# A change to a kernel

A Trainium2 kernel in raw Bass. Each change is traced through the code before it is run; then its result is given, and at the end why.

## The inputs

From the reference program:

~~~python
kernel_name = 'mk_cond_seq_d2_seqx_r8_a44a9b'
~~~

The reference program's inputs, by name, type and shape:

~~~text
x: float32 [16, 128, 128]
cond_1024: float32 [16, 128]
mask_BxS_bk1: bool [16, 128]
L0_cond_norm1_w: float32 [128]
L0_cond_film1_w: float32 [128, 256]
L0_cond_film1_b: float32 [256]
L0_cond_q_w: float32 [128, 128]
L0_cond_q_b: float32 [128]
L0_cond_k_w: float32 [128, 128]
L0_cond_k_b: float32 [128]
L0_cond_v_w: float32 [128, 128]
L0_cond_v_b: float32 [128]
L0_cond_proj_w: float32 [128, 128]
L0_cond_proj_b: float32 [128]
L0_cond_norm2_w: float32 [128]
L0_cond_film2_w: float32 [128, 256]
L0_cond_film2_b: float32 [256]
L0_cond_mlp_w1: float32 [128, 512]
L0_cond_mlp_b1: float32 [512]
L0_cond_mlp_w2: float32 [512, 128]
L0_cond_mlp_b2: float32 [128]
L1_cond_qkv_w: float32 [384, 128]
L1_cond_qkv_b: float32 [384]
L1_cond_proj_w: float32 [128, 128]
L1_cond_proj_b: float32 [128]
L1_cond_fc1_w: float32 [512, 128]
L1_cond_fc1_b: float32 [512]
L1_cond_fc2_w: float32 [128, 512]
L1_cond_fc2_b: float32 [128]
L1_cond_ada_w: float32 [768, 128]
L1_cond_ada_b: float32 [768]
~~~

## The kernel

This version passes the check below. Parts that the changes do not touch are left out, as marked.

~~~python
from contextlib import ExitStack
import concourse.bass as bass
from concourse import mybir
F32 = mybir.dt.float32
F32R = mybir.dt.float32r
BF16 = mybir.dt.bfloat16
I32 = mybir.dt.int32
ALU = mybir.AluOpType
ACT = mybir.ActivationFunctionType
AX = mybir.AxisListType
B, N, C = 16, 128, 128
H, HD = 16, 8
F = 4 * C
FC = F // C
G = 4
EPS = 1e-6
MASKED = -1e9
MASK_ROW, MAX_ROW = 1, 2
TILE, STEP = 32, 4
LEAD = 7
S_BANK = (0, 1, 0, 4)
T_BANK = (2, 5, 2, 3)
UP_BANK = (5, 2, 3, 0, 1) + (4, 2, 3, 0, 1) * 3
DOWN_BANK = (5, 7)
_W = [("cond", B), ("film1", 2 * C), ("film2", 2 * C), ("cols0", 16), ("qt", C), ("kt", C), ("vt", C),
      ("proj", C), ("x_end", 0), ("mlp1", F), ("mlp2", F), ("m_end", 0), ("ada", 6 * C),
      ("cols1", 16), ("q1", C), ("k1", C), ("v1", C), ("proj1", C), ("fc1", F), ("fc2", F)]
W_AT, _n = {}, 0
for _name, _size in _W:
    W_AT[_name] = _n
    _n += _size
W_ALL = _n
_R = [("proj_b", C), ("mlp_b2", C), ("proj1_b", C), ("fc2_b", C), ("gate_b", 2 * C)]
# ... lines 34 to 37 left out
R_ALL = _n
def build(nc, x, weights, rows, mask, gates, out):
    with ExitStack() as ctx:
        def sb(name, shape, dt=F32):
            return ctx.enter_context(nc.sbuf_tensor(name, shape, dt))
        def sem(name):
            return ctx.enter_context(nc.semaphore(name))
        W = sb("W", [128, W_ALL])
        R = sb("R", [128, R_ALL])
        xs = sb("xs", [N, B, C])
# ... lines 48 to 61 left out
        hT = [sb(f"hT{u}", [C, G, N]) for u in range(2)]
        scale = sb("scale", [C, 4, B])
        shift = sb("shift", [C, 4, B])
# ... lines 65 to 67 left out
        v0 = [flat[:, 1024 + 520 * u:1024 + 520 * u + 516].rearrange("p (g c) -> p g c", g=G) for u in range(2)]
        folded = flat[:, 2064:2064 + 2 * C + 3]
        wvp, key_row, key_mat, query_key, query_bias = (folded[:, a:b] for a, b in (
            (0, C + 1), (C, C + 1), (C + 1, 2 * C + 1), (2 * C + 1, 2 * C + 2), (2 * C + 2, 2 * C + 3)))
# ... lines 72 to 77 left out
        bias_a = sb("bias_a", [N, C])
# ... lines 79 to 94 left out
        aug_rows = nc.dram_tensor("aug_rows", (3, B, N), F32, kind="Internal").ap()
# ... lines 96 to 101 left out
        vx = [sb(f"vx{u}", [N, G, 8 * 64]) for u in range(2)]
# ... lines 103 to 109 left out
        attn = [sb(f"attn{u}", [N, C]) for u in range(2)]
        gated = [sb(f"gated{u}", [N, C]) for u in range(2)]
        ps = ctx.enter_context(nc.psum_tensor("ps", [128, 8, 512], F32))
        def bank(i):
            return ps[:, i, :].rearrange("p (g n) -> p g n", g=G)
        def w(name, size=C, at=0):
            a = W_AT[name] + at
            return W[:, a:a + size]
        def row(name, size=C, at=0):
            a = R_AT[name] + at
            return R[:, a:a + size]
        def col(name, j):
            return w(name, 1, j)
        COL = {"q_b": 0, "k_b": 1, "v_b": 2, "n1": 3, "n2": 4, "film1": 5, "film2": 7, "mlp_b1": 9}
        COL1 = {"ada": 0, "v_b": 6, "fc1": 7, "q_b": 11, "k_b": 12}
        names = """x_in0 x_in1 x_in2 x_in3 w_film w_attn0 w_ada w_mlp0 w_block1 rows_in mask_in mask_rin gate_out gate_in y_out
            ident_ok half_ok spare_ok stats_ok fold_mm fold_ok qcol_ok a_xa a_true a_first a_TA a_sq0 a_ms0 a_sq a_ms a_xd a_hd film_mm film_one film_ok silu_e silu_one silu_ok
            ada_mm ada_ok gate_ok  wvp_mm wvp_ok bias_ok bcol_ok pbias_ok zero_ok pad_zero aug_ok aug_out aug_in maskb_ok c_vinit
            a_pow a_xn a_xb a_T a_h a_Q a_K a_V a_qT a_kT a_v a_S a_max a_exp a_PT a_pT a_PV a_rden a_res
            b_pow b_xn b_xb b_T b_h b_M1 b_gelu b_M2 b_res
            c_pow c_xb c_gp c_xc c_Tx c_h c_Q c_K c_V c_q c_k c_v c_qs c_ks c_vh
# ... lines 131 to 133 left out
        PER_GROUP = 2 * G + 2
        def stats_end(k, g):
            n = G * k + g
            return PER_GROUP * (n - 1)
        K_BANK = (7, 6, 6, 6)
        V_BANK = (4, 6, 6, 6)
        block = ctx.enter_context(nc.Block())
        @block.sync
        def _(sp):
            for g in range(2):
                sp.dma_start(xs[:, G * g:G * g + G], x[:, G * g:G * g + G]).then_inc(s[f"x_in{g}"], 16)
            sp.dma_start(R[:, :], rows.partition_broadcast(128)).then_inc(s["rows_in"], 16)
            for g in range(2, 4):
                sp.dma_start(xs[:, G * g:G * g + G], x[:, G * g:G * g + G]).then_inc(s[f"x_in{g}"], 16)
            for n, (a, b) in enumerate((("ada", "q1"), ("mlp1", "m_end"), ("q1", None))):
                a, b = W_AT[a], W_AT[b] if b else W_ALL
                sp.dma_start(W[:, a:b], weights[:, a:b]).then_inc(s[("w_ada", "w_mlp0", "w_block1")[n]], 16)
            sp.dma_start(mask_i, mask.rearrange("b n -> (b n)").partition_broadcast(128)).then_inc(s["mask_in"], 16)
            zeros = gate[:, B // 2:B].rearrange("n b g c -> n (b g c)")
            sp.wait_ge(s["zero_ok"], 1)
            for to in (q_pad, k_pad):
                sp.dma_start(to[:].rearrange("p t b n -> p t (b n)"), zeros.unsqueeze(1).broadcast_to((128, 4, B * N)))\
                    .then_inc(s["pad_zero"], 16)
            for to in vx:
                sp.dma_start(to[:].rearrange("n b z -> n (b z)"), zeros).then_inc(s["pad_zero"], 16)
            sp.wait_ge(s["pad_zero"], 64)
            sp.wait_ge(s["aug_ok"], 3)
            sp.dma_start(aug_rows.rearrange("k b n -> b k n"), aug[:]).then_inc(s["aug_out"], 16)
            sp.wait_ge(s["aug_out"], 16)
            for k, (to, at) in enumerate(((q_pad, MASK_ROW), (k_pad, MASK_ROW), (k_pad, MAX_ROW))):
                sp.dma_start(to[at:128:TILE].rearrange("r t b n -> r t (b n)"),
                             aug_rows[k].rearrange("b n -> (b n)").partition_broadcast(4).unsqueeze(1)
                             .broadcast_to((4, 4, B * N))).then_inc(s["aug_in"], 16)
            sp.wait_ge(s["gate_ok"], 1)
            sp.dma_start(gates, gate_rows[:].rearrange("b g c -> b (g c)")).then_inc(s["gate_out"], 16)
            sp.wait_ge(s["gate_out"], 16)
            sp.wait_ge(s["maskb_ok"], 1)
            sp.dma_start(gate[:], gates.rearrange("b f -> (b f)").partition_broadcast(128)).then_inc(s["gate_in"], 16)
            def spread(to, of, g, signal):
                sp.dma_start(to[0:128:STEP, :, G * g:G * g + G], of[:]).then_inc(s[signal], 16)
            def spread_q(g):
                sp.wait_ge(s["c_q"], g + 1)
                spread(q_pad, q_sb, g, "c_qs")
            def spread_k(g):
                sp.wait_ge(s["c_k"], g + 1)
                spread(k_pad, k_sb, g, "c_ks")
            def shift(b):
                sp.wait_ge(s["c_nm"], b + 1)
                sp.dma_start(q_pad[MAX_ROW:128:TILE, :, b], nmT[b % 2][:]).then_inc(s["c_nms" + "01"[b % 2]], 16)
            spread_q(0)
            spread_k(0)
            for b in range(B):
                if b and b % G == 0 and b // G + 1 < B // G:
                    spread_q(b // G + 1)
                if b % G == 1 and b // G + 1 < B // G:
                    spread_k(b // G + 1)
                shift(b)
                if b == 0:
                    spread_q(1)
            for n, (b, size) in enumerate(((0, G), (G, G), (2 * G, G), (3 * G, 2), (B - 2, 1), (B - 1, 1))):
                sp.wait_ge(s["d_res"], n + 1)
                sp.dma_start(out[:, b:b + size], xs[:, b:b + size]).then_inc(s["y_out"], 16)
            sp.wait_ge(s["y_out"], 6 * 16)
        @block.tensor
        def _(pe):
            mm = nc.tensor.matmul
            def transposes(dst, src, signal):
                for j in range(G):
                    ins = nc.tensor.transpose(dst[:, j], src[:, j], ident[:])
                ins.then_inc(signal, 1)
            def warm(n):
                for _ in range(n):
                    mm(ps[:, 3, 0:N], ident[:], ident[:], start=True, stop=True, skip_group_check=True)
            def a_first_norm():
                for j in range(G):
                    pe.wait_ge(s[("a_xn", "a_xd")[j % 2]], j // 2 + 1)
                    ins = nc.tensor.transpose(bank(0 if j < 2 else 4)[:, j], xn[0][:, j], ident[:])
                    if j % 2:
                        ins.then_inc(s[("a_TA", "a_T")[j // 2]], 1)
            def a_first_query():
                pe.wait_ge(s["fold_ok"], 1)
                for half in range(2):
                    pe.wait_ge(s[("a_hd", "a_h")[half]], 1)
                    ins = mm(ps[:, 1, 2 * N * half:2 * N * half + 2 * N], key_mat, hT[0][:, 2 * half:2 * half + 2],
                             start=True, stop=True, skip_group_check=True)
                ins.then_inc(s["a_Q"], 1)
            def a_norm(g):
                pe.wait_ge(s["a_xn"], g + 2)
                transposes(bank(0), xn[g % 2], s["a_T"])
            def a_query(g):
                pe.wait_ge(s["a_h"], g + 1)
                pe.wait_ge(s["a_qT"], g)
                mm(ps[:, 1, :], key_mat, hT[g % 2][:], start=True, stop=True).then_inc(s["a_Q"], 1)
            def a_value(g):
                pe.wait_ge(s["wvp_ok"], 1)
                if g:
                    pe.wait_ge(s["a_v"], g)
                for j in range(G):
                    to = ps[:, 3, 129 * j:129 * j + 129] if j < 3 else ps[:, 2, 0:129]
                    ins = mm(to, hT[g % 2][:, j], wvp, start=True, stop=True, skip_group_check=True)
                ins.then_inc(s["a_V"], 1)
            def a_scores(g):
                u = g % 2
                pe.wait_ge(s["a_qT"], g + 1)
                for j in range(G):
                    ins = mm(bank(4 + 3 * u)[:, j], qT[u][:, j], hT[u][:, j], start=True, stop=True, skip_group_check=True)
                ins.then_inc(s["a_S"], 1)
                pe.wait_ge(s["a_v"], g + 1)
            def a_turn(g):
                pe.wait_ge(s["a_exp"], G * (g + 1))
                transposes(bank(5), p0[g % 2], s["a_PT"])
            def a_weighted(g):
                pe.wait_ge(s["a_pT"], g + 1)
                if g:
                    pe.wait_ge(s["a_res"], G * g)
                for j in range(G):
                    ins = mm(bank(6)[:, j], pT0[g % 2][:, j], v0[g % 2][:, j, 0:C], start=True, stop=True, skip_group_check=True)
                ins.then_inc(s["a_PV"], 1)
            def m_norm(p, g, t_bank):
                pe.wait_ge(s[p + "xn"], g + 1)
                if g:
                    pe.wait_ge(s[p + "h"], g)
                transposes(bank(t_bank), xn[g % 2], s[p + "T"])
            def b_up(g, fs=range(FC)):
                for f in fs:
                    if f == 0:
                        pe.wait_ge(s["b_h"], g + 1)
                    if g:
                        pe.wait_ge(s["b_gelu"], FC * (g - 1) + f + 1)
                    mm(ps[:, f, :], w("mlp1", C, C * f), hT[g % 2][:], start=True, stop=True).then_inc(s["b_M1"], 1)
            def b_down(g, js=range(G)):
                pe.wait_ge(s["b_gelu"], FC * (g + 1))
                if g:
                    pe.wait_ge(s["b_res"], g)
                for j in js:
                    for f in range(FC):
                        ins = mm(bank(5)[:, j], hid[g % 2][:, f, j], w("mlp2", C, C * f),
                                 start=(f == 0), stop=(f == FC - 1), skip_group_check=True)
                    if j == G - 1:
                        ins.then_inc(s["b_M2"], 1)
# ... lines 274 to 292 left out
            def d_last(j, o_bank):
                pe.wait_ge(s["d_w2"], j - 1)
                for f in range(FC):
                    ins = mm(bank(o_bank)[:, j], hid[1][:, f, j], hc[j % 2][:, f], start=(f == 0), stop=(f == FC - 1),
                             skip_group_check=True)
                ins.then_inc(s["d_M2"], 1)
            def turn_x(b):
                pe.wait_ge(s["c_xc"], b + 1)
                if b < LEAD + 1:
                    dst = ps[:, 6, N * (b % G):N * (b % G) + N]
                else:
                    dst = ps[:, 7, 2 * N:3 * N]
                nc.tensor.transpose(dst, xc[b % 4][:], ident[:]).then_inc(s["c_Tx"], 1)
            def project_q(g):
                pe.wait_ge(s["c_h"], G * (g + 1))
                mm(ps[:, 6, :], w("q1"), hc[g % 2][:], start=True, stop=True).then_inc(s["c_Q"], 1)
            def project_k(g):
                mm(ps[:, K_BANK[g], :], w("k1"), hc[g % 2][:], start=True, stop=True).then_inc(s["c_K"], 1)
            def project_v(g):
                for j in range(G):
                    ins = mm(bank(V_BANK[g])[:, j], hc[g % 2][:, j], w("v1"), start=True, stop=True,
                             skip_group_check=True)
                ins.then_inc(s["c_V"], 1)
            def second_value(half):
                if half:
                    pe.wait_ge(s["c_vh"], 1)
                for j in (2 * half, 2 * half + 1):
                    mm(ps[:, 7, N * (j % 2):N * (j % 2) + N], hc[1][:, j], w("v1"), start=True, stop=True,
                       skip_group_check=True)
            def heads(held, moved, b, r, t, to):
                some = slice(TILE * r, TILE * r + TILE)
                return mm(bank(to)[:, t], held[some, t, b], moved[some, t, b], start=True, stop=True, skip_group_check=True)
            def score(b, r, t, to):
                return heads(q_pad, k_pad, b, r, t, to)
            def score_t(b, r, t, to):
                return heads(k_pad, q_pad, b, r, t, to)
            def whole_scores(b):
                for t in range(4):
                    for r in range(4):
                        ins = score(b, r, t, r)
                        if t == 3 and r % 2:
                            ins.then_inc(s["c_S"], 1)
            def whole_scores_t(b):
                for t in range(4):
                    for r in range(4):
                        ins = score_t(b, r, t, r)
                        if t == 3 and r > 1:
                            ins.then_inc(s["c_T"], 1)
# ... lines 341 to 349 left out
            def shifted(b):
                pe.wait_ge(s["c_nms" + "01"[b % 2]], 16 * (b // 2 + 1))
# ... lines 352 to 360 left out
            def second_slot(b):
                if b == 2:
                    pe.wait_ge(s["c_v"], 1)
                    pe.wait_ge(s["b_res"], 4)
                pe.wait_ge(s["c_max"], 4 * b + 1)
                pe.wait_ge(s["c_exp"], 4 * (b - 2) + 1)
                slot(b, 1)
            def turn_maxima(b):
                pe.wait_ge(s["c_max"], 4 * b + 4)
                nc.tensor.transpose(ps[0:16, 6 if b else 7, 3 * N:4 * N], nm[b % 2][:], ident[:]).then_inc(s["c_NT"], 1)
# ... lines 371 to 379 left out
            def back_a(b):
                pe.wait_ge(s["c_oT"], 2 * b + 2)
                if b:
                    pe.wait_ge(s["c_on"], b)
                for e in range(2):
                    ins = nc.tensor.transpose(ps[:, 6, 128 * e:128 * e + 128], oT[b % 2][:, e], ident[:])
                ins.then_inc(s["c_T2"], 1)
            def back_b(b):
                pe.wait_ge(s["c_on"], b + 1)
                if b > 1:
                    pe.wait_ge(s["c_at"], b - 1)
                nc.tensor.transpose(ps[:, 7, N:2 * N], on[b % 2][:].rearrange("n h d -> n (h d)"), ident[:]).then_inc(s["c_T3"], 1)
            def back_c(b):
                pe.wait_ge(s["c_onT"], b + 1)
                mm(ps[:, 7, 0:C], onT[b % 2][:], w("proj1"), start=True, stop=True).then_inc(s["c_pr"], 1)
# ... lines 395 to 432 left out
            warm(10)
            pe.wait_ge(s["w_film"], 16)
            for j in range(4):
                ins = mm(ps[:, 7, B * j:B * j + B], w(("film1", "film2")[j // 2], C, C * (j % 2)), w("cond", B),
                         start=(j == 0), stop=True, skip_group_check=True)
            ins.then_inc(s["film_mm"], 1)
            warm(6)
            pe.wait_ge(s["w_attn0"], 16)
            pe.wait_ge(s["qcol_ok"], 1)
            at = 2 * N
# ... lines 443 to 447 left out
            a_first_norm()
            mm(ps[:, 5, 0:C], w("vt"), w("proj"), start=True, stop=True, skip_group_check=True).then_inc(s["wvp_mm"], 1)
            pe.wait_ge(s["bcol_ok"], 1)
            pe.wait_ge(s["fold_ok"], 1)
            mm(ps[:, 6, 0:C], bcol[:], w("proj"), start=True, stop=True, skip_group_check=True).then_inc(s["wvp_mm"], 1)
            a_first_query()
            pe.wait_ge(s["a_xa"], 1)
            a_norm(1)
            a_value(0)
            a_scores(0)
            for g in range(3):
                a_query(g + 1)
                a_value(g + 1)
                if g < 2:
                    a_norm(g + 2)
                if g == 0:
                    pe.wait_ge(s["bias_ok"], 1)
                a_turn(g)
                if g == 2:
                    m_norm("b_", 0, 4)
                a_scores(g + 1)
                a_weighted(g)
            pe.wait_ge(s["w_mlp0"], 16)
            b_up(0)
            a_turn(3)
# ... lines 473 to 482 left out
            pe.wait_ge(s["w_block1"], 16)
            pe.wait_ge(s["bcol_ok"], 2)
            mm(ps[:, 7, 3 * C:4 * C], bcol1[:], w("proj1"), start=False, stop=True, skip_group_check=True)\
                .then_inc(s["ada_mm"], 1)
# ... lines 487 to 585 left out
        def _(act):
            a = nc.scalar.activation
            act.dma_start(W[:, 0:W_AT["qt"]], weights[:, 0:W_AT["qt"]]).then_inc(s["w_film"], 16)
            act.dma_start(W[:, W_AT["qt"]:W_AT["x_end"]], weights[:, W_AT["qt"]:W_AT["x_end"]]).then_inc(s["w_attn0"], 16)
            act.dma_start(mask_ri[:], mask).then_inc(s["mask_rin"], 16)
            act.wait_ge(s["x_in0"], 16)
            for j in range(2, G):
                a(gtmp[:, j], xs[:, j], ACT.Square, accum_out=first_sum[:, j - 2:j - 1]).then_inc(s["a_sq0"], 1)
            act.wait_ge(s["w_film"], 16)
            a(cond_e[:], w("cond", B), ACT.Exp, scale=-1.0).then_inc(s["silu_e"], 1)
            def affine(p, g, k, src, js=range(G)):
                act.wait_ge(s[p + "T"], g + 1)
                for j in js:
                    b = G * g + j
                    ins = a(hT[g % 2][:, j], src[:, j], ACT.Identity, bias=shift[:, k, b:b + 1],
                            scale=scale[:, k, b:b + 1])
                ins.then_inc(s[p + "h"], 1)
            def a_q(g):
                act.wait_ge(s["a_Q"], g + 1)
                a(qT[g % 2], bank(1), ACT.Identity, bias=query_key).then_inc(s["a_qT"], 1)
            def a_v(g):
                act.wait_ge(s["a_V"], g + 1)
                a(v0[g % 2][:, 0:3], ps[:, 3, 0:387].rearrange("n (b c) -> n b c", b=3), ACT.Copy)
                a(v0[g % 2][:, 3], ps[:, 2, 0:129], ACT.Copy).then_inc(s["a_v"], 1)
            def a_exp(g):
                u = g % 2
                act.wait_ge(s["a_true"], 2 * g + 2)
                for j in range(G):
                    a(p0[u][:, j], bank(4 + 3 * u)[:, j], ACT.Exp, bias=emax[:, u, j:j + 1],
                      accum_out=aden[:, u, j:j + 1]).then_inc(s["a_exp"], 1)
            act.wait_ge(s["x_in1"], 16)
            act.wait_ge(s["a_sq0"], 2)
            for j in range(G):
                a(gtmp[:, j], xs[:, G + j], ACT.Square, accum_out=square_sum[:, j:j + 1]).then_inc(s["a_sq"], 1)
            act.wait_ge(s["fold_mm"], 1)
            a(folded[:, C:2 * C + 3], ps[:, 6, 2 * N:3 * N + 3], ACT.Copy, scale=C ** -0.5).then_inc(s["fold_ok"], 1)
            act.wait_ge(s["film_ok"], 1)
            affine("a_", 0, 0, bank(4), range(2, G))
            act.wait_ge(s["wvp_mm"], 1)
            a(wvp[:, 0:C], ps[:, 5, 0:C], ACT.Copy).then_inc(s["wvp_ok"], 1)
            act.wait_ge(s["a_pow"], 2)
            for j in range(2, G):
                ins = a(xn[1][:, j], xs[:, G + j], ACT.Copy, scale=rstd[:, 0, G + j:G + j + 1])
            ins.then_inc(s["a_xa"], 1)
            a_q(0)
            affine("a_", 1, 0, bank(0))
            a_v(0)
            a_exp(0)
            for g in range(1, 4):
                a_q(g)
                a_v(g)
                if g < 3:
                    affine("a_", g + 1, 0, bank(0))
                else:
                    affine("b_", 0, 1, bank(4))
                a_exp(g)
            def b_gelus(g, fs=range(FC)):
                for f in fs:
                    act.wait_ge(s["b_M1"], FC * g + f + 1)
                    if g > 1:
                        act.wait_ge(s["b_M2"], g - 1)
                    a(hid[g % 2][:, f], bank(f), ACT.Gelu, bias=col("cols0", COL["mlp_b1"] + f)).then_inc(s["b_gelu"], 1)
            b_gelus(0)
            affine("b_", 1, 1, bank(4))
# ... lines 650 to 654 left out
            def front_h(b):
                act.wait_ge(s["c_Tx"], {0: G, G: LEAD + 1}.get(b, b + 1))
                act.wait_ge(s["ada_ok"], 1)
                src = ps[:, 6, N * (b % G):N * (b % G) + N] if b < LEAD + 1 else ps[:, 7, 2 * N:3 * N]
                a(hc[b // G % 2][:, b % G], src, ACT.Identity, bias=shift[:, 2, b:b + 1],
                  scale=scale[:, 2, b:b + 1]).then_inc(s["c_h"], 1)
            def front_k(g):
                act.wait_ge(s["c_K"], g + 1)
                if g:
                    act.wait_ge(s["c_ks"], 16 * g)
                a(k_sb[:], bank(K_BANK[g]), ACT.Identity, bias=col("cols1", COL1["k_b"])).then_inc(s["c_k"], 1)
            def second_v(half):
                v = ps[:, 7, 0:2 * N].rearrange("n (a k d) -> n a k d", k=2, d=HD)
                slots = vx[1][:].rearrange("n b (a z) -> n (b a) z", z=64)[:, 16 * half:16 * half + 16]
                for k in range(2):
                    ins = a(slots[:, :, 48 * k:48 * k + HD], v[:, :, k], ACT.Copy)
                ins.then_inc(s["c_v" if half else "c_vh"], 1)
            def front_v(g):
                act.wait_ge(s["c_V"], g + 1 if g < 2 else g)
                v = ps[:, V_BANK[g], :].rearrange("n (a k d) -> n a k d", k=2, d=HD)
                slots = vx[g % 2][:].rearrange("n b (a z) -> n (b a) z", z=64)
                for k in range(2):
                    ins = a(slots[:, :, 48 * k:48 * k + HD], v[:, :, k], ACT.Copy)
                ins.then_inc(s["c_v"], 1)
            def weights_of(b, r, of):
                act.wait_ge(s["c_T"], 2 * b + (1 if b < B - 2 and r > 1 or r == 2 else 2))
                a(pT[b % 2][:, r], bank(of), ACT.Exp, scale=HD ** -0.5).then_inc(s["c_exp"], 1)
            def turned_o(b):
                act.wait_ge(s["c_T3"], b + 1)
                if b:
                    act.wait_ge(s["c_pr"], b)
                else:
                    act.wait_ge(s["c_Tx"], LEAD + 6)
                a(onT[b % 2][:], ps[:, 7, N:2 * N], ACT.Copy).then_inc(s["c_onT"], 1)
            def back_o(b):
                act.wait_ge(s["c_PV"], b + 1)
                for e in range(2):
                    a(oT[b % 2][:, e], ps[:, 7, N * e:N * e + N], ACT.Copy).then_inc(s["c_oT"], 1)
            def projected(b):
                act.wait_ge(s["c_pr"], b + 1)
                if b > 1:
                    act.wait_ge(s["c_ga"], b - 1)
                a(attn[b % 2][:], ps[:, 7, 0:C], ACT.Copy).then_inc(s["c_at"], 1)
# ... lines 698 to 739 left out
            def last_exps(b):
                for r in (2, 3, 0, 1):
                    weights_of(b, r, r)
# ... lines 743 to 764 left out
        def _(dve):
# ... lines 766 to 768 left out
            def statistics(k, g):
                ok = s["stats_ok"]
                base = stats_end(k, g) - PER_GROUP
                if base:
                    dve.wait_ge(ok, base)
                for j in range(G):
                    v.bn_stats(bn[:, j], xs[:, G * g + j]).then_inc(ok, 1)
                for j in range(G):
                    dve.wait_ge(ok, base + j + 1)
                    v.bn_aggr(agg[:, j], bn[:, j]).then_inc(ok, 1)
                ve = var_eps[:, k, G * g:G * g + G]
                dve.wait_ge(ok, base + 2 * G)
                if k < 2:
                    v.tensor_tensor(mean_sq[:], agg[:, :, 0], agg[:, :, 0], ALU.mult).then_inc(ok, 1)
                    dve.wait_ge(ok, base + 2 * G + 1)
                    v.scalar_tensor_tensor(out=ve, in0=agg[:, :, 1], scalar=EPS, in1=mean_sq[:], op0=ALU.add, op1=ALU.add)\
                        .then_inc(ok, 1)
                else:
                    v.tensor_copy(mean[:, 0, G * g:G * g + G], agg[:, :, 0]).then_inc(ok, 1)
                    v.tensor_scalar(ve, agg[:, :, 1], EPS, None, ALU.add).then_inc(ok, 1)
# ... lines 789 to 795 left out
                                          ALU.subtract, ALU.mult)
                ins.then_inc(s["d_xn"], 1)
            def film(k):
                dve.wait_ge(s["film_mm"], 1)
                c, n = (("film1", "n1"), ("film2", "n2"))[k]
                v.tensor_scalar(scale[:, k, :], ps[:, 7, 2 * B * k:2 * B * k + B], col("cols0", COL[c]), 1.0,
                                ALU.add, ALU.add).then_inc(s["film_one"], 1)
                v.tensor_scalar(shift[:, k, :], ps[:, 7, 2 * B * k + B:2 * B * k + 2 * B],
                                col("cols0", COL[c] + 1), None, ALU.add).then_inc(s["film_one"], 1)
                dve.wait_ge(s["film_one"], 2 * k + 2)
                v.tensor_scalar(scale[:, k, :], scale[:, k, :], col("cols0", COL[n]), None, ALU.mult)\
                    .then_inc(s["film_ok"], 1)
            dve.wait_ge(s["x_in0"], 16)
            for j in range(2):
                v.bn_stats(bn[:, j], xs[:, j]).then_inc(s["a_first"], 1)
            for j in range(2):
                dve.wait_ge(s["a_first"], j + 1)
# ... lines 813 to 820 left out
            for j in (1, 3):
                v.tensor_scalar(xn[0][:, j], xs[:, j], rstd[:, 0, j:j + 1], None, ALU.mult).then_inc(s["a_xd"], 1)
            dve.wait_ge(s["a_TA"], 1)
            dve.wait_ge(s["film_ok"], 1)
            for j in range(2):
                ins = v.tensor_scalar(hT[0][:, j], bank(0)[:, j], scale[:, 0, j:j + 1], shift[:, 0, j:j + 1],
                                      ALU.mult, ALU.add)
            ins.then_inc(s["a_hd"], 1)
            film(1)
            dve.wait_ge(s["silu_e"], 1)
            v.tensor_scalar(cond_s[:], cond_e[:], 1.0, None, ALU.add).then_inc(s["silu_one"], 1)
            dve.wait_ge(s["silu_one"], 1)
            v.reciprocal(cond_r[:], cond_s[:]).then_inc(s["silu_one"], 1)
            dve.wait_ge(s["silu_one"], 2)
            v.tensor_tensor(silu[:], w("cond", B), cond_r[:], ALU.mult).then_inc(s["silu_ok"], 1)
            dve.wait_ge(s["wvp_mm"], 2)
            dve.wait_ge(s["rows_in"], 16)
            v.tensor_tensor(bias_a[:], ps[:, 6, 0:C], row("proj_b"), ALU.add).then_inc(s["bias_ok"], 1)
            dve.wait_ge(s["x_in2"], 16)
            statistics(0, 2)
            def a_max(g):
                u = g % 2
                dve.wait_ge(s["a_S"], g + 1)
                v.tensor_reduce(amax[:, u, :], bank(4 + 3 * u), AX.X, ALU.max, negate=True).then_inc(s["a_max"], 1)
                dve.wait_ge(s["a_max"], g + 1)
                dve.wait_ge(s["a_v"], g + 1)
                row_term = v0[u][:, :, C]
                v.scalar_tensor_tensor(out=amax[:, u, :], in0=amax[:, u, :], scalar=query_bias, in1=row_term,
                                       op0=ALU.subtract, op1=ALU.subtract).then_inc(s["a_true"], 1)
                dve.wait_ge(s["a_true"], 2 * g + 1)
                v.scalar_tensor_tensor(out=emax[:, u, :], in0=amax[:, u, :], scalar=query_bias, in1=row_term,
                                       op0=ALU.add, op1=ALU.add).then_inc(s["a_true"], 1)
            def a_turn(g):
                dve.wait_ge(s["a_PT"], g + 1)
                v.tensor_copy(pT0[g % 2][:], bank(5)).then_inc(s["a_pT"], 1)
            def a_residual(g):
                u = g % 2
                dve.wait_ge(s["a_exp"], G * (g + 1))
                v.reciprocal(arden[:, u, :], aden[:, u, :]).then_inc(s["a_rden"], 1)
                dve.wait_ge(s["a_rden"], g + 1)
                dve.wait_ge(s["a_xb"], g + 1)
                dve.wait_ge(s["a_PV"], g + 1)
                for j in range(G):
                    b = G * g + j
                    v.scalar_tensor_tensor(out=xs[:, b], in0=bank(6)[:, j], scalar=arden[:, u, j:j + 1], in1=xb[:, b],
                                           op0=ALU.mult, op1=ALU.add).then_inc(s["a_res"], 1)
            dve.wait_ge(s["x_in3"], 16)
            statistics(0, 3)
            a_max(0)
            for g in range(4):
                if g == 3:
                    statistics(1, 2)
                a_turn(g)
                if g in (1, 2):
                    statistics(1, g - 1)
                if g < 3:
                    a_max(g + 1)
                a_residual(g)
                dve.wait_ge(s["a_res"], G * (g + 1))
            statistics(1, 3)
            def b_residual(g):
                b = G * g
                dve.wait_ge(s["b_M2"], g + 1)
                dve.wait_ge(s["b_xb"], g + 1)
                v.tensor_tensor(xs[:, b:b + G], bank(5), xb[:, b:b + G], ALU.add).then_inc(s["b_res"], 1)
                dve.wait_ge(s["b_res"], g + 1)
            def d_residual(g, j, n):
# ... lines 888 to 913 left out
            def maximum(b, r, of):
                dve.wait_ge(s["c_S"], 2 * b + 1 + r // 2)
                v.tensor_reduce(nm[b % 2][:, 4 * r:4 * r + 4], bank(of), AX.X, ALU.max, negate=True).then_inc(s["c_max"], 1)
            def turned_max(b):
                dve.wait_ge(s["c_NT"], b + 1)
                v.tensor_copy(nmT[b % 2][:], ps[0:16, 6 if b else 7, 3 * N:4 * N]).then_inc(s["c_nm"], 1)
# ... lines 920 to 926 left out
            def next_statistics(b):
                dve.wait_ge(s["c_res"], b + 1)
                v.bn_stats(bn_c[:, b % 2], xs[:, b]).then_inc(s["c_st"], 1)
                dve.wait_ge(s["c_st"], 2 * b + 1)
                v.bn_aggr(stat[:, b], bn_c[:, b % 2]).then_inc(s["c_st"], 1)
# ... lines 932 to 943 left out
            def sums(b):
                dve.wait_ge(s["c_PV"], b + 1)
                v.tensor_copy(oT[b % 2][:].rearrange("c e n -> c (e n)"), ps[:, 4, 0:2 * N]).then_inc(s["c_oT"], 2)
# ... lines 947 to 997 left out
        def _(pool):
# ... lines 999 to 1005 left out
            def root(k, g, signal):
                if k == 0 and g == 0:
                    pool.wait_ge(s["a_sq0"], 2)
                    p.tensor_scalar(var_eps[:, 0, 2:G], first_sum[:], 1.0 / C, EPS, ALU.mult, ALU.add).then_inc(s["a_ms0"], 1)
                    pool.wait_ge(s["a_ms0"], 1)
                    pool.wait_ge(s["a_first"], 6)
                elif k == 0 and g == 1:
                    pool.wait_ge(s["a_sq"], G)
                    p.tensor_scalar(var_eps[:, 0, G:2 * G], square_sum[:], 1.0 / C, EPS, ALU.mult, ALU.add).then_inc(s["a_ms"], 1)
                    pool.wait_ge(s["a_ms"], 1)
                elif k < 3:
                    pool.wait_ge(s["stats_ok"], stats_end(k, g))
                else:
                    pool.wait_ge(s["c_st"], 2 * G * (g + 1))
                    p.tensor_scalar(var_eps[:, k, G * g:G * g + G], stat[:, G * g:G * g + G, 1], 1.0, EPS, ALU.mult, ALU.add)\
                        .then_inc(s["d_var"], 1)
                    pool.wait_ge(s["d_var"], g + 1)
                pool.wait_ge(s["half_ok"], 1)
                p.tensor_tensor(rstd[:, k, G * g:G * g + G], var_eps[:, k, G * g:G * g + G], half[:, 0:G], ALU.pow)\
                    .then_inc(signal, 1)
            def bias_add(g, bias, signal):
                b = G * g
                p.tensor_tensor(xb[:, b:b + G], xs[:, b:b + G], bias.unsqueeze(1).broadcast_to((N, G, C)), ALU.add)\
                    .then_inc(signal, 1)
            def norm(k, g, p_, js=range(G)):
                root(k, g, s[p_ + "pow"])
                pool.wait_ge(s[p_ + "pow"], g + 1)
                if g > 1:
                    pool.wait_ge(s[p_ + "T"], g - 1)
                elif k == 1:
                    pool.wait_ge(s["a_T"], g + 3)
                for j in js:
                    b = G * g + j
                    ins = p.tensor_scalar(xn[g % 2][:, j], xs[:, b], rstd[:, k, b:b + 1], 0.0, ALU.mult, ALU.add)
                ins.then_inc(s[p_ + "xn"], 1)
            pool.wait_ge(s["ident_ok"], 2)
            pool.wait_ge(s["w_film"], 16)
            p.tensor_scalar(qcol[:], ident[:], 0.0, col("cols0", COL["q_b"]), ALU.mult, ALU.add).then_inc(s["qcol_ok"], 1)
            p.tensor_scalar(bcol[:], ident[:], 0.0, col("cols0", COL["v_b"]), ALU.mult, ALU.add).then_inc(s["bcol_ok"], 1)
            root(0, 0, s["a_pow"])
            pool.wait_ge(s["a_pow"], 1)
            for j in (0, 2):
                p.tensor_scalar(xn[0][:, j], xs[:, j], rstd[:, 0, j:j + 1], 0.0, ALU.mult, ALU.add).then_inc(s["a_xn"], 1)
            norm(0, 1, "a_", range(2))
            pool.wait_ge(s["bias_ok"], 1)
            bias_add(0, bias_a[:], s["a_xb"])
            norm(0, 2, "a_")
            bias_add(1, bias_a[:], s["a_xb"])
            norm(0, 3, "a_")
            bias_add(2, bias_a[:], s["a_xb"])
            bias_add(3, bias_a[:], s["a_xb"])
            def next_bias(g):
                pool.wait_ge(s["a_res"], G * (g + 1))
                bias_add(g, row("mlp_b2"), s["b_xb"])
            pool.wait_ge(s["rows_in"], 16)
            norm(1, 0, "b_")
            next_bias(0)
            pool.wait_ge(s["w_ada"], 16)
            p.tensor_scalar(bcol1[:], ident[:], 0.0, col("cols1", COL1["v_b"]), ALU.mult, ALU.add).then_inc(s["bcol_ok"], 1)
            pool.wait_ge(s["mask_rin"], 16)
            p.tensor_scalar(aug[:, 0, :], mask_ri[:], 1.0, 0.0, ALU.mult, ALU.add).then_inc(s["aug_ok"], 1)
            p.tensor_scalar(aug[:, 1, :], mask_ri[:], -MASKED, MASKED, ALU.mult, ALU.add).then_inc(s["aug_ok"], 1)
            norm(1, 1, "b_")
            next_bias(1)
            pool.wait_ge(s["mask_in"], 16)
            p.tensor_scalar(mask_b[:].rearrange("p b n -> p (b n)"), mask_i, 1.0, 0.0,
                            ALU.mult, ALU.add).then_inc(s["maskb_ok"], 1)
            norm(1, 2, "b_")
            next_bias(2)
            norm(1, 3, "b_")
            next_bias(3)
            pool.wait_ge(s["pad_zero"], 64)
            for t in vx:
                for k in range(2):
                    z = t[:].rearrange("n b (a z) -> n (b a) z", z=64)[:, :, 48 * k + HD:48 * k + HD + 1]
                    ins = p.memset(z, 1.0)
                ins.then_inc(s["c_vinit"], 1)
            def front_x(b):
                pool.wait_ge(s["c_pow"], b // G + 1)
                if b > 3:
                    pool.wait_ge(s["c_Tx"], b - 3)
                p.tensor_scalar(xc[b % 4][:], xs[:, b], mean[:, 0, b:b + 1], rstd[:, 2, b:b + 1], ALU.subtract, ALU.mult)\
                    .then_inc(s["c_xc"], 1)
            def prepare(b):
                p.tensor_tensor(gtmp[:, b % 2], gate[:, b, 0, :], pbias1[:], ALU.mult).then_inc(s["c_gp"], 1)
                pool.wait_ge(s["c_gp"], b + 1)
                p.tensor_tensor(xb[:, b], xs[:, b], gtmp[:, b % 2], ALU.add).then_inc(s["c_xb"], 1)
            def residual(b):
                pool.wait_ge(s["c_at"], b + 1)
                p.tensor_tensor(gated[b % 2][:], attn[b % 2][:], gate[:, b, 0, :], ALU.mult).then_inc(s["c_ga"], 1)
                pool.wait_ge(s["c_ga"], b + 1)
                pool.wait_ge(s["c_xb"], b + 1)
                p.tensor_tensor(xs[:, b], gated[b % 2][:], xb[:, b], ALU.add).then_inc(s["c_res"], 1)
            for b in range(LEAD + 1):
                if b % G == 0:
                    root(2, b // G, s["c_pow"])
                front_x(b)
            pool.wait_ge(s["gate_in"], 16)
            pool.wait_ge(s["pbias_ok"], 1)
            def d_bias(g):
                b = G * g
# ... lines 1107 to 1109 left out
                pool.wait_ge(s["d_gp"], g + 1)
                p.tensor_tensor(xb[:, b:b + G], xs[:, b:b + G], gtmp[:], ALU.add).then_inc(s["d_xb"], 1)
                pool.wait_ge(s["d_xb"], g + 1)
            def first_norm(g):
                pool.wait_ge(s["d_pow"], g + 1)
                for j in range(G):
                    b = G * g + j
                    ins = p.tensor_scalar(xn[g][:, j], xs[:, b], stat[:, b, 0:1], rstd[:, 3, b:b + 1], ALU.subtract, ALU.mult)
                ins.then_inc(s["d_xn"], 1)
# ... lines 1119 to 1151 left out
def kernel(**inputs):
# ... lines 1153 to 1158 left out
    def columns(*vectors):
        cols = np.concatenate([v.reshape(-1, 128) for v in vectors]).T
        return np.concatenate([cols, np.zeros((128, 16 - cols.shape[1]), np.float32)], axis=1)
# ... lines 1162 to 1184 left out
    aps = [nc.dram_tensor(n, v.shape, mybir.dt.from_np(v.dtype), kind="ExternalInput").ap() for n, v in in_map.items()]
    gates = nc.dram_tensor("gates", (B, 2 * C), F32, kind="Internal").ap()
    out = nc.dram_tensor("out", (N, B, C), F32, kind="ExternalOutput").ap()
# ... lines 1188 to 1191 left out
~~~

## The check

Each version is built for the chip and then run in the instruction-level simulator with its race detector on. The run must end, and the outputs must be finite and agree with the reference within bounds. A version can fail by a data race, a semaphore race, a deadlock, NaN or inf, wrong values, a read of memory that it has not written, or a refusal by the build. The simulator fills memory that was never written with NaN and refuses most reads of bytes that still belong to an earlier tile.

## Change 1, to the kernel above

~~~diff
--- before.py
+++ after.py
@@ -110,6 +110,7 @@
         attn = [sb(f"attn{u}", [N, C]) for u in range(2)]
         gated = [sb(f"gated{u}", [N, C]) for u in range(2)]
         ps = ctx.enter_context(nc.psum_tensor("ps", [128, 8, 512], F32))
+        a_products = ps.rearrange("p b n -> p (b n)")[:, 3 * 512 - 129:3 * 512 + 387].rearrange("p (g c) -> p g c", g=G)
         def bank(i):
             return ps[:, i, :].rearrange("p (g n) -> p g n", g=G)
         def w(name, size=C, at=0):
@@ -124,7 +125,7 @@
         COL1 = {"ada": 0, "v_b": 6, "fc1": 7, "q_b": 11, "k_b": 12}
         names = """x_in0 x_in1 x_in2 x_in3 w_film w_attn0 w_ada w_mlp0 w_block1 rows_in mask_in mask_rin gate_out gate_in y_out
             ident_ok half_ok spare_ok stats_ok fold_mm fold_ok qcol_ok a_xa a_true a_first a_TA a_sq0 a_ms0 a_sq a_ms a_xd a_hd film_mm film_one film_ok silu_e silu_one silu_ok
-            ada_mm ada_ok gate_ok  wvp_mm wvp_ok bias_ok bcol_ok pbias_ok zero_ok pad_zero aug_ok aug_out aug_in maskb_ok c_vinit
+            ada_mm ada_ok gate_ok  wvp_mm wvp_ok bias_ok bcol_ok pbias_ok zero_ok pad_zero aug_ok aug_out aug_in maskb_ok c_vinit c_vzero
             a_pow a_xn a_xb a_T a_h a_Q a_K a_V a_qT a_kT a_v a_S a_max a_exp a_PT a_pT a_PV a_rden a_res
             b_pow b_xn b_xb b_T b_h b_M1 b_gelu b_M2 b_res
             c_pow c_xb c_gp c_xc c_Tx c_h c_Q c_K c_V c_q c_k c_v c_qs c_ks c_vh
@@ -135,16 +136,20 @@
         def stats_end(k, g):
             n = G * k + g
             return PER_GROUP * (n - 1)
+        FILM_BANK = (2, 7)
         K_BANK = (7, 6, 6, 6)
         V_BANK = (4, 6, 6, 6)
         block = ctx.enter_context(nc.Block())
         @block.sync
         def _(sp):
-            for g in range(2):
+            def load_x(g):
                 sp.dma_start(xs[:, G * g:G * g + G], x[:, G * g:G * g + G]).then_inc(s[f"x_in{g}"], 16)
+            load_x(0)
+            sp.dma_start(W[:, W_AT["qt"]:W_AT["x_end"]], weights[:, W_AT["qt"]:W_AT["x_end"]]).then_inc(s["w_attn0"], 16)
+            load_x(1)
+            load_x(2)
             sp.dma_start(R[:, :], rows.partition_broadcast(128)).then_inc(s["rows_in"], 16)
-            for g in range(2, 4):
-                sp.dma_start(xs[:, G * g:G * g + G], x[:, G * g:G * g + G]).then_inc(s[f"x_in{g}"], 16)
+            load_x(3)
             for n, (a, b) in enumerate((("ada", "q1"), ("mlp1", "m_end"), ("q1", None))):
                 a, b = W_AT[a], W_AT[b] if b else W_ALL
                 sp.dma_start(W[:, a:b], weights[:, a:b]).then_inc(s[("w_ada", "w_mlp0", "w_block1")[n]], 16)
@@ -154,9 +159,7 @@
             for to in (q_pad, k_pad):
                 sp.dma_start(to[:].rearrange("p t b n -> p t (b n)"), zeros.unsqueeze(1).broadcast_to((128, 4, B * N)))\
                     .then_inc(s["pad_zero"], 16)
-            for to in vx:
-                sp.dma_start(to[:].rearrange("n b z -> n (b z)"), zeros).then_inc(s["pad_zero"], 16)
-            sp.wait_ge(s["pad_zero"], 64)
+            sp.wait_ge(s["pad_zero"], 32)
             sp.wait_ge(s["aug_ok"], 3)
             sp.dma_start(aug_rows.rearrange("k b n -> b k n"), aug[:]).then_inc(s["aug_out"], 16)
             sp.wait_ge(s["aug_out"], 16)
@@ -224,21 +227,21 @@
                 pe.wait_ge(s["a_h"], g + 1)
                 pe.wait_ge(s["a_qT"], g)
                 mm(ps[:, 1, :], key_mat, hT[g % 2][:], start=True, stop=True).then_inc(s["a_Q"], 1)
-            def a_value(g):
+            def a_value(g, js=range(G)):
                 pe.wait_ge(s["wvp_ok"], 1)
                 if g:
                     pe.wait_ge(s["a_v"], g)
-                for j in range(G):
-                    to = ps[:, 3, 129 * j:129 * j + 129] if j < 3 else ps[:, 2, 0:129]
-                    ins = mm(to, hT[g % 2][:, j], wvp, start=True, stop=True, skip_group_check=True)
-                ins.then_inc(s["a_V"], 1)
+                    pe.wait_ge(s["a_true"], 2 * g)
+                for j in js:
+                    ins = mm(a_products[:, j], hT[g % 2][:, j], wvp, start=True, stop=True, skip_group_check=True)
+                    if j == G - 1:
+                        ins.then_inc(s["a_V"], 1)
             def a_scores(g):
                 u = g % 2
                 pe.wait_ge(s["a_qT"], g + 1)
                 for j in range(G):
                     ins = mm(bank(4 + 3 * u)[:, j], qT[u][:, j], hT[u][:, j], start=True, stop=True, skip_group_check=True)
                 ins.then_inc(s["a_S"], 1)
-                pe.wait_ge(s["a_v"], g + 1)
             def a_turn(g):
                 pe.wait_ge(s["a_exp"], G * (g + 1))
                 transposes(bank(5), p0[g % 2], s["a_PT"])
@@ -260,6 +263,9 @@
                         pe.wait_ge(s["b_h"], g + 1)
                     if g:
                         pe.wait_ge(s["b_gelu"], FC * (g - 1) + f + 1)
+                    elif f == 2:
+                        pe.wait_ge(s["a_true"], 8)
+                        pe.wait_ge(s["a_v"], 4)
                     mm(ps[:, f, :], w("mlp1", C, C * f), hT[g % 2][:], start=True, stop=True).then_inc(s["b_M1"], 1)
             def b_down(g, js=range(G)):
                 pe.wait_ge(s["b_gelu"], FC * (g + 1))
@@ -433,10 +439,11 @@
             warm(10)
             pe.wait_ge(s["w_film"], 16)
             for j in range(4):
-                ins = mm(ps[:, 7, B * j:B * j + B], w(("film1", "film2")[j // 2], C, C * (j % 2)), w("cond", B),
-                         start=(j == 0), stop=True, skip_group_check=True)
-            ins.then_inc(s["film_mm"], 1)
-            warm(6)
+                ins = mm(ps[:, FILM_BANK[j // 2], B * j:B * j + B], w(("film1", "film2")[j // 2], C, C * (j % 2)),
+                         w("cond", B), start=True, stop=True, skip_group_check=True)
+                if j % 2:
+                    ins.then_inc(s["film_mm"], 1)
+            warm(2)
             pe.wait_ge(s["w_attn0"], 16)
             pe.wait_ge(s["qcol_ok"], 1)
             at = 2 * N
@@ -451,22 +458,24 @@
             pe.wait_ge(s["fold_ok"], 1)
             mm(ps[:, 6, 0:C], bcol[:], w("proj"), start=True, stop=True, skip_group_check=True).then_inc(s["wvp_mm"], 1)
             a_first_query()
+            a_value(0, range(2))
             pe.wait_ge(s["a_xa"], 1)
             a_norm(1)
-            a_value(0)
-            a_scores(0)
-            for g in range(3):
-                a_query(g + 1)
-                a_value(g + 1)
-                if g < 2:
-                    a_norm(g + 2)
-                if g == 0:
+            a_value(0, range(2, G))
+            for g in range(4):
+                a_scores(g)
+                if g == 1:
                     pe.wait_ge(s["bias_ok"], 1)
-                a_turn(g)
+                if g:
+                    a_weighted(g - 1)
+                if g < 3:
+                    a_query(g + 1)
+                    a_value(g + 1)
+                    if g < 2:
+                        a_norm(g + 2)
+                    a_turn(g)
                 if g == 2:
                     m_norm("b_", 0, 4)
-                a_scores(g + 1)
-                a_weighted(g)
             pe.wait_ge(s["w_mlp0"], 16)
             b_up(0)
             a_turn(3)
@@ -586,7 +595,6 @@
         def _(act):
             a = nc.scalar.activation
             act.dma_start(W[:, 0:W_AT["qt"]], weights[:, 0:W_AT["qt"]]).then_inc(s["w_film"], 16)
-            act.dma_start(W[:, W_AT["qt"]:W_AT["x_end"]], weights[:, W_AT["qt"]:W_AT["x_end"]]).then_inc(s["w_attn0"], 16)
             act.dma_start(mask_ri[:], mask).then_inc(s["mask_rin"], 16)
             act.wait_ge(s["x_in0"], 16)
             for j in range(2, G):
@@ -605,8 +613,7 @@
                 a(qT[g % 2], bank(1), ACT.Identity, bias=query_key).then_inc(s["a_qT"], 1)
             def a_v(g):
                 act.wait_ge(s["a_V"], g + 1)
-                a(v0[g % 2][:, 0:3], ps[:, 3, 0:387].rearrange("n (b c) -> n b c", b=3), ACT.Copy)
-                a(v0[g % 2][:, 3], ps[:, 2, 0:129], ACT.Copy).then_inc(s["a_v"], 1)
+                a(v0[g % 2][:], a_products, ACT.Copy).then_inc(s["a_v"], 1)
             def a_exp(g):
                 u = g % 2
                 act.wait_ge(s["a_true"], 2 * g + 2)
@@ -630,15 +637,16 @@
             a_q(0)
             affine("a_", 1, 0, bank(0))
             a_v(0)
-            a_exp(0)
-            for g in range(1, 4):
-                a_q(g)
-                a_v(g)
+            for g in range(4):
+                a_exp(g)
                 if g < 3:
-                    affine("a_", g + 1, 0, bank(0))
-                else:
+                    a_q(g + 1)
+                if g < 2:
+                    affine("a_", g + 2, 0, bank(0))
+                if g < 3:
+                    a_v(g + 1)
+                if g == 2:
                     affine("b_", 0, 1, bank(4))
-                a_exp(g)
             def b_gelus(g, fs=range(FC)):
                 for f in fs:
                     act.wait_ge(s["b_M1"], FC * g + f + 1)
@@ -796,11 +804,11 @@
                                           ALU.subtract, ALU.mult)
                 ins.then_inc(s["d_xn"], 1)
             def film(k):
-                dve.wait_ge(s["film_mm"], 1)
+                dve.wait_ge(s["film_mm"], k + 1)
                 c, n = (("film1", "n1"), ("film2", "n2"))[k]
-                v.tensor_scalar(scale[:, k, :], ps[:, 7, 2 * B * k:2 * B * k + B], col("cols0", COL[c]), 1.0,
+                v.tensor_scalar(scale[:, k, :], ps[:, FILM_BANK[k], 2 * B * k:2 * B * k + B], col("cols0", COL[c]), 1.0,
                                 ALU.add, ALU.add).then_inc(s["film_one"], 1)
-                v.tensor_scalar(shift[:, k, :], ps[:, 7, 2 * B * k + B:2 * B * k + 2 * B],
+                v.tensor_scalar(shift[:, k, :], ps[:, FILM_BANK[k], 2 * B * k + B:2 * B * k + 2 * B],
                                 col("cols0", COL[c] + 1), None, ALU.add).then_inc(s["film_one"], 1)
                 dve.wait_ge(s["film_one"], 2 * k + 2)
                 v.tensor_scalar(scale[:, k, :], scale[:, k, :], col("cols0", COL[n]), None, ALU.mult)\
@@ -826,6 +834,11 @@
                 ins = v.tensor_scalar(hT[0][:, j], bank(0)[:, j], scale[:, 0, j:j + 1], shift[:, 0, j:j + 1],
                                       ALU.mult, ALU.add)
             ins.then_inc(s["a_hd"], 1)
+            dve.wait_ge(s["x_in2"], 16)
+            statistics(0, 2)
+            dve.wait_ge(s["wvp_mm"], 2)
+            dve.wait_ge(s["rows_in"], 16)
+            v.tensor_tensor(bias_a[:], ps[:, 6, 0:C], row("proj_b"), ALU.add).then_inc(s["bias_ok"], 1)
             film(1)
             dve.wait_ge(s["silu_e"], 1)
             v.tensor_scalar(cond_s[:], cond_e[:], 1.0, None, ALU.add).then_inc(s["silu_one"], 1)
@@ -833,18 +846,13 @@
             v.reciprocal(cond_r[:], cond_s[:]).then_inc(s["silu_one"], 1)
             dve.wait_ge(s["silu_one"], 2)
             v.tensor_tensor(silu[:], w("cond", B), cond_r[:], ALU.mult).then_inc(s["silu_ok"], 1)
-            dve.wait_ge(s["wvp_mm"], 2)
-            dve.wait_ge(s["rows_in"], 16)
-            v.tensor_tensor(bias_a[:], ps[:, 6, 0:C], row("proj_b"), ALU.add).then_inc(s["bias_ok"], 1)
-            dve.wait_ge(s["x_in2"], 16)
-            statistics(0, 2)
             def a_max(g):
                 u = g % 2
                 dve.wait_ge(s["a_S"], g + 1)
                 v.tensor_reduce(amax[:, u, :], bank(4 + 3 * u), AX.X, ALU.max, negate=True).then_inc(s["a_max"], 1)
                 dve.wait_ge(s["a_max"], g + 1)
-                dve.wait_ge(s["a_v"], g + 1)
-                row_term = v0[u][:, :, C]
+                dve.wait_ge(s["a_V"], g + 1)
+                row_term = a_products[:, :, C]
                 v.scalar_tensor_tensor(out=amax[:, u, :], in0=amax[:, u, :], scalar=query_bias, in1=row_term,
                                        op0=ALU.subtract, op1=ALU.subtract).then_inc(s["a_true"], 1)
                 dve.wait_ge(s["a_true"], 2 * g + 1)
@@ -864,19 +872,18 @@
                     b = G * g + j
                     v.scalar_tensor_tensor(out=xs[:, b], in0=bank(6)[:, j], scalar=arden[:, u, j:j + 1], in1=xb[:, b],
                                            op0=ALU.mult, op1=ALU.add).then_inc(s["a_res"], 1)
+            a_max(0)
             dve.wait_ge(s["x_in3"], 16)
             statistics(0, 3)
-            a_max(0)
-            for g in range(4):
-                if g == 3:
-                    statistics(1, 2)
+            a_turn(0)
+            for g in range(1, 4):
+                a_max(g)
+                a_residual(g - 1)
+                dve.wait_ge(s["a_res"], G * g)
+                statistics(1, g - 1)
                 a_turn(g)
-                if g in (1, 2):
-                    statistics(1, g - 1)
-                if g < 3:
-                    a_max(g + 1)
-                a_residual(g)
-                dve.wait_ge(s["a_res"], G * (g + 1))
+            a_residual(3)
+            dve.wait_ge(s["a_res"], 4 * G)
             statistics(1, 3)
             def b_residual(g):
                 b = G * g
@@ -1047,13 +1054,12 @@
             for j in (0, 2):
                 p.tensor_scalar(xn[0][:, j], xs[:, j], rstd[:, 0, j:j + 1], 0.0, ALU.mult, ALU.add).then_inc(s["a_xn"], 1)
             norm(0, 1, "a_", range(2))
+            norm(0, 2, "a_")
             pool.wait_ge(s["bias_ok"], 1)
             bias_add(0, bias_a[:], s["a_xb"])
-            norm(0, 2, "a_")
-            bias_add(1, bias_a[:], s["a_xb"])
             norm(0, 3, "a_")
-            bias_add(2, bias_a[:], s["a_xb"])
-            bias_add(3, bias_a[:], s["a_xb"])
+            for g in range(1, 4):
+                bias_add(g, bias_a[:], s["a_xb"])
             def next_bias(g):
                 pool.wait_ge(s["a_res"], G * (g + 1))
                 bias_add(g, row("mlp_b2"), s["b_xb"])
@@ -1074,12 +1080,15 @@
             next_bias(2)
             norm(1, 3, "b_")
             next_bias(3)
-            pool.wait_ge(s["pad_zero"], 64)
-            for t in vx:
-                for k in range(2):
-                    z = t[:].rearrange("n b (a z) -> n (b a) z", z=64)[:, :, 48 * k + HD:48 * k + HD + 1]
-                    ins = p.memset(z, 1.0)
-                ins.then_inc(s["c_vinit"], 1)
+            def clear_v():
+                for u in range(2):
+                    p.memset(vx[u][:].rearrange("n b z -> n (b z)"), 0.0).then_inc(s["c_vzero"], 1)
+                for u, t in enumerate(vx):
+                    pool.wait_ge(s["c_vzero"], u + 1)
+                    for k in range(2):
+                        z = t[:].rearrange("n b (a z) -> n (b a) z", z=64)[:, :, 48 * k + HD:48 * k + HD + 1]
+                        ins = p.memset(z, 1.0)
+                    ins.then_inc(s["c_vinit"], 1)
             def front_x(b):
                 pool.wait_ge(s["c_pow"], b // G + 1)
                 if b > 3:
@@ -1097,6 +1106,8 @@
                 pool.wait_ge(s["c_xb"], b + 1)
                 p.tensor_tensor(xs[:, b], gated[b % 2][:], xb[:, b], ALU.add).then_inc(s["c_res"], 1)
             for b in range(LEAD + 1):
+                if b == G:
+                    clear_v()
                 if b % G == 0:
                     root(2, b // G, s["c_pow"])
                 front_x(b)
~~~

### Trace

1. Hunks in order.
- `a_products`: a view of `ps`, columns 3\*512-129 to 3\*512+387, four pieces of 129.
- Names: adds `c_vzero`.
- `FILM_BANK = (2, 7)`; the SP queue now loads `w_attn0`; x loads are reordered.
- `vx` is no longer zeroed by DMA; the `pad_zero` wait drops from 64 to 32.
- `a_value` takes `js`, writes `a_products` and waits on `a_v` and `a_true`; `a_scores` loses its `a_v` wait.
- `b_up(0)` gains waits at f=2.
- Film matmuls use banks 2 and 7 with two `film_mm` increments; `warm(6)` becomes `warm(2)`.
- PE, ACT, DVE and Pool orders for the first attention change.
- `a_v` becomes one copy; `a_max` reads its row term from PSUM.
- Pool gets `clear_v` at b=4.

2. Bounds of `a_products`. The start is 1407. Piece 0 is 1407..1535, bank 2 columns 383..511. Pieces 1, 2 and 3 are 1536..1922, bank 3 columns 0..386. Does a matmul cross a bank? None does. The ACT copy spans banks 2 and 3 in one read; the Trainium skill's advanced-details page allows one instruction to read several banks. `v0[u]` is 516 columns as 4 by 129, so shapes match. The DVE `scalar_tensor_tensor` has in0 in SBUF and only in1 in PSUM, within the one-PSUM-input rule.

3. Film. j=0,1 write bank 2 columns 0:32; j=2,3 write bank 7 columns 32:64. `film` reads `2*B*k` in `FILM_BANK[k]`: 0:32 and 32:64. Each matmul has `start=True`; clearing bits leaves the neighbour's data, and nothing accumulates. Waits are k+1 against totals 1 and 2.
Can `a_value(0)` hit bank 2 while film(0) reads it? It waits `wvp_ok`, which ACT raises after `act.wait_ge(s["film_ok"], 1)`, raised after film(0)'s reads. Can `a_scores(1)` overwrite bank 7 before the later film(1)? It waits `a_qT` 2; ACT's `a_q(1)` follows `a_exp(0)`, which waits `a_true` 2, produced by DVE `a_max(0)` after `film(1)`. Ordered.

4. PE opening. `a_first_query` has waited `a_hd` and `a_h` 1, so `hT[0]` is complete for `a_value(0, range(2))`. `wvp` column C comes from `fold_ok`, columns 0:C from `wvp_ok`; both are waited. `a_V` rises only at j=3. `a_norm(1)` waits `a_xn` 3 and `a_xa` 1; bank 0's DVE reader finished at `a_hd`.

5. PE loop by hand.
g=0: scores0 (bank 4), query1, value1, norm2, turn0.
g=1: scores1 (bank 7), weighted0, query2, value2, norm3, turn1.
g=2: scores2, weighted1, query3, value3, turn2, m_norm.
g=3: scores3, weighted2. Then `b_up(0)`, `a_turn(3)`.
ACT: q0, affine1, v0; exp0, q1, affine2, v1; exp1, q2, affine3, v2; exp2, q3, v3, b affine; exp3.
DVE: max0, stats(0,3), turn0; max1, residual0, stats(1,0), turn1; max2, residual1, stats(1,1), turn2; max3, residual2, stats(1,2), turn3; residual3.

6. Is there a cycle? value1 needs `a_v` 1 and `a_true` 2: both follow value0 and scores0. turn0 needs `a_exp` 4. scores1 needs q1, which follows exp0. weighted0 needs `a_pT` 1, from turn0. query2 needs `a_h` 3 from affine2, whose `a_T` 3 is norm2. value2 needs `a_true` 4 from max1: `a_S` 2 and `a_V` 2 are issued. norm3 needs `a_xn` 5, so `stats_ok` 20; DVE reaches stats(0,3) after max0. turn1 needs `a_exp` 8. weighted1 needs `a_pT` 2 and `a_res` 4: residual0 needs `a_PV` 1 and `a_xb` 1, both earlier. m_norm needs `stats_ok` 30, reached before DVE's turn1. scores3 needs q3 after exp2. `b_up(0)` needs `b_h` 1, issued before exp3, and `a_true` 8 from max3, which needs only scores3 and value3. No cycle.

7. Buffer reuse.
- `hT`: affine2 waits `a_T` 3, and norm2 is behind scores0 and value0. affine3 is behind scores1. The b affine waits `b_T` 1, behind scores2 and value2.
- `qT`: q2 waits `a_Q` 3, behind scores0; q3 is behind scores1.
- `v0`: v2 waits `a_V` 3, behind weighted0; v3 is behind weighted1.
- `emax`: max2 follows turn1 (`a_exp` 8); max3 follows turn2.
- `aden`: exp2 waits `a_true` 6, and max2 follows residual0; exp3 waits for max3, after residual1.
- `p0[0]`: exp2 depends on `a_S` 3, behind turn0. `pT0[0]`: turn2 depends on `a_PT` 3, behind weighted0.
- Bank 5: turn(g+1) follows weighted(g), which waits `a_pT`. Bank 6: `bias_ok` and `a_res` guard it. Bank 4: m_norm follows turn2 with `a_exp` 12.

8. Removed wait in `a_scores`: did it protect banks 2 and 3 or `v0`? `a_weighted(0)` reads `v0[0]`. `a_value(1)` waited `a_v` 1 earlier on PE. The same holds for g=1 and 2 through value2 and value3. For g=3, `b_up(0)` waits `a_v` 4 at f=2 before the later work. Its `a_true` 8 also covers the DVE row reads before banks 2 and 3 are overwritten. Banks 0 and 1 are covered by `b_h` 1, behind affine3 and q3 on in-order ACT.

9. ACT `a_v(g)` and DVE `a_max(g)` both wait only for `a_V` g+1 on this data and may read banks 2 and 3 together. Is that a fault? There is no byte hazard, since both are reads. The Trainium skill's PSUM page says read against read on one bank and quadrant can raise a collision on silicon. The printed lines do not show whether the simulator models that; usually max reduction delays the DVE read. This stays a residual risk.

10. DVE and Pool. Statistics run (0,2), (0,3), (1,0), (1,1), (1,2), (1,3): ends 10, 20, 30, 40, 50, 60, matching `stats_end`. Pool norm(0,2) needs 10 and `a_T` 1; it no longer waits for `bias_ok`, and needs nothing from it. norm(0,3) needs `a_T` 2, after norm1. `bias_add(g)` reads `xs` before residual(g), which waits `a_xb` g+1. `bias_a` is written before `bias_ok`.

11. `clear_v`: `memset` 0 raises `c_vzero` to 1 and 2; the ones wait u+1 and then raise `c_vinit` to 2, as before. The zeros finish before the ones, across Q7 cores too. It precedes front_x(4) and waits on nothing external. The `c_vinit` waiter is in left-out lines and its count is unchanged. SP zeroes q_pad and k_pad with one DMA each: 2 times 16 is 32. Its later overwrite of `gate` stands behind that wait. Any waiter for `pad_zero` in left-out lines cannot be seen.

12. `w_attn0` still receives one increment of 16, from one DMA over the same columns. x loads keep their own semaphores.

13. Weighing: no deadlock, stale read or overwrite was found. The riskiest new access is the PSUM row term in `a_max`, protected from the next write by `pe.wait_ge(s["a_true"], 2 * g)` and, at the end, by `pe.wait_ge(s["a_true"], 8)`. The shared ACT/DVE read of banks 2 and 3 is the main doubt. The forecast is a pass.

Verdict before the run: it passes the check (chance of passing: 82 in 100).

### Result

The version failed with a data race.

~~~text
PsumBankConflict: PSUM bank conflict (core 0): DVE READ(ps) and the earlier Activation READ(ps) both use PSUM bank 2, partitions 0-31, and nothing orders them: the earlier instruction is Activation instruction #21 and engine DVE is only synchronized with Activation instructions through #16.
Prior Instruction I-1804 : ACT Activation wait:S[a_V]>=1 out=[dt.float32@shared_set+1024:[[4096, 128], [1, 516]]] in=[dt.float32@ps_set+1407:[[4096, 128], [1, 516]], 0, 1, 0] func=ActivationFunctionType.Copy  update:S[a_v]++1
Current Instruction I-2351 : DVE TensorScalarPtr wait:S[a_V]>=1 out=[dt.float32@amax_set:[[8, 128], [1, 4]]] in=[dt.float32@amax_set:[[8, 128], [1, 4]], dt.float32@shared_set+2322:[[4096, 128], [1, 1]], dt.float32@ps_set+1535:[[4096, 128], [129, 4]]] op0=AluOpType.subtract reverse0=False op1=AluOpType.subtract reverse1=False apply_transpose=False is_tensor_scalar_addr=False is_scalar_tensor_tensor=True is_tensor_tensor_scan=False negate_second_output=False  update:S[a_true]++1
  F
~~~

## Trying a fix

Step 9 found this fault. I-1804, ACT's `a_v(0)` copy, and I-2351, DVE's first row-term read, both wait only for `a_V` >= 1 and share bank 2. DVE is synchronized through Activation #16, short of #21. The repair makes DVE wait for the copy's `a_v`.

~~~diff
--- before.py
+++ after.py
@@ -852,5 +852,5 @@
                 v.tensor_reduce(amax[:, u, :], bank(4 + 3 * u), AX.X, ALU.max, negate=True).then_inc(s["a_max"], 1)
                 dve.wait_ge(s["a_max"], g + 1)
-                dve.wait_ge(s["a_V"], g + 1)
+                dve.wait_ge(s["a_v"], g + 1)
                 row_term = a_products[:, :, C]
                 v.scalar_tensor_tensor(out=amax[:, u, :], in0=amax[:, u, :], scalar=query_bias, in1=row_term,
~~~

`a_v` at g + 1 follows ACT's copy, so DVE reads banks 2 and 3 after it. The next copy follows `a_value(g + 1)`, which waits for both `a_true` increments. No cycle appears: `a_v(g)` comes before `a_exp(g)` on ACT and needs no result of `a_max(g)`. The wait also implies `a_V`. The remaining risk is a second fault in the reordered or left-out lines that the first one hid. Chance of passing: 87 in 100.

The patched version passed the check.

The pass confirms that waiting for `a_v` orders the DVE row read behind ACT's copy for all four groups, and that no hidden fault showed in the check; the patched version was not run on a chip. The patch cures the fault. It gives up only the freedom of that read to run beside the copy or ahead of it, and keeps the row term read from `a_products`. The printed lines show no second place to mend.

## Why change 1 failed

The deciding rule, in the message and on the Trainium skill's PSUM page, is that two engines may not use one bank and quadrant unordered, reads included. Before the change DVE waited for `a_v` and read the row term from `v0` in SBUF, so only ACT read the products in banks 2 and 3. A chip can be harmed: the page measured `PSUM_COLLISION` and wrong data for overlapping ScalarE and VectorE reads. Whether these overlap in time was not run.

The trace in hindsight. Step 9 found the place and the pair, then discounted it. It said that "the printed lines do not show whether the simulator models that" and that "usually max reduction delays the DVE read". The check fails a version for any data race, the PSUM page that the step cites counts reads against reads, and a usual delay is not an order. Step 13 kept this as a doubt and forecast a pass.

For banks 2 and 3, step 8 looked only at overwrites, through `a_true` 8, and not at reader against reader. Step 2 checked one PSUM input per DVE instruction, which holds but does not bear on two engines.

Step 7 says that the `p0[0]` rewrite in exp2 depends on `a_S` 3 "behind turn0"; that order holds, since scores2 follows turn0 on PE and exp2 waits for `a_true` 6.

To carry over. When a change moves a VectorE operand from an SBUF copy to the PSUM source of that copy, check that a semaphore orders it against the ScalarE read of the same bank and quadrant, even though both only read.
